# A change to a kernel

A Trainium2 kernel in raw Bass. Each change is traced through the code before it is run; then its result is given, and at the end why.

## The inputs

The reference program's inputs, by name, type and shape:

~~~text
x: float32 [32, 128, 128]
cond_1024: float32 [32, 128]
L0_cond_weight: float32 [128, 128]
L0_attn_W_qkv: float32 [128, 3072]
L0_attn_W_out: float32 [1024, 128]
L0_cond2_W_f: float32 [128, 128]
L0_cond2_b_f: float32 [128]
L0_cond2_W_i: float32 [128, 128]
L0_cond2_b_i: float32 [128]
L0_cond2_W_h: float32 [128, 128]
L0_cond2_b_h: float32 [128]
L0_ffn_cn_w1: float32 [128, 128]
L0_ffn_cn_b1: float32 [128]
L0_ffn_cn_w2: float32 [128, 64]
L0_ffn_cn_b2: float32 [64]
L0_ffn_cn_w3: float32 [64, 32]
L0_ffn_cn_b3: float32 [32]
L0_ffn_cn_w4: float32 [32, 1]
L0_ffn_cn_b4: float32 [1]
L0_ffn_gc_w1: float32 [128, 64]
L0_ffn_gc_b1: float32 [64]
L0_ffn_gc_w2: float32 [64, 32]
L0_ffn_gc_b2: float32 [32]
L0_ffn_gc_w3: float32 [32, 1]
L0_ffn_gc_b3: float32 [1]
L0_ffn_adaptive_range: float32 [1]
L1_cond_gate_w: float32 [384, 4]
L1_cond_gate_b: float32 [4]
L1_cond_time_w: float32 [128, 8]
L1_cond_time_b: float32 [8]
L1_cond_ew1: float32 [4, 128, 512]
L1_cond_eb1: float32 [4, 512]
L1_cond_ew2: float32 [4, 512, 128]
L1_cond_eb2: float32 [4, 128]
L1_cond_sw1: float32 [128, 512]
L1_cond_sb1: float32 [512]
L1_cond_sw2: float32 [512, 128]
L1_cond_sb2: float32 [128]
L1_attn_Wq: float32 [128, 128]
L1_attn_bq: float32 [128]
L1_attn_Wk: float32 [128, 128]
L1_attn_bk: float32 [128]
L1_attn_Wv: float32 [128, 128]
L1_attn_bv: float32 [128]
L1_attn_gamma: float32 [128]
L1_attn_beta: float32 [128]
L1_cond2_base_layer: float32 [128, 128]
L1_cond2_w1: float32 [128, 128]
L1_cond2_b1: float32 [128]
L1_cond2_w2: float32 [128, 2048]
L1_cond2_b2: float32 [2048]
L1_cond2_ln_g: float32 [128]
L1_cond2_ln_b: float32 [128]
L1_ffn_slot_init: float32 [64, 128]
L1_ffn_w1: float32 [256, 64]
L1_ffn_b1: float32 [64]
L1_ffn_w2: float32 [64, 64]
L1_ffn_b2: float32 [64]
L1_ffn_tau: float32 [1]
L1_ffn_Wih: float32 [384, 128]
L1_ffn_Whh: float32 [384, 128]
L1_ffn_bih: float32 [384]
L1_ffn_bhh: float32 [384]
L1_ffn_wq: float32 [128, 32]
L1_ffn_bq: float32 [32]
L1_ffn_wk: float32 [128, 32]
L1_ffn_bk: float32 [32]
L1_ffn_wv: float32 [128, 128]
L1_ffn_bv: float32 [128]
L1_ffn_ln_g: float32 [128]
L1_ffn_ln_b: float32 [128]
L1_ffn_wvp: float32 [128, 128]
L1_ffn_bvp: float32 [128]
L1_ffn_wo: float32 [128, 128]
L1_ffn_bo: float32 [128]
~~~

## The kernel

This version passes the check below. Parts that the changes do not touch are left out, as marked.

~~~python
from contextlib import ExitStack
import numpy as np
import concourse.bass as bass
from concourse import mybir
F32 = mybir.dt.float32
F32R = mybir.dt.float32r
ALU = mybir.AluOpType
ACTF = mybir.ActivationFunctionType
AX = mybir.AxisListType
B, T, D = 32, 128, 128
# ... lines 11 to 17 stand in the diff
    ("gw1", 64), ("gw2", 32), ("gw3", 128), ("gb1", 1), ("gb2", 1), ("gb3", 1), ("ar", 1), ("twist", 128),
    ("gatew", 12), ("gateb", 4), ("timew", 8), ("timeb", 8), ("lower", 16),
    ("ew1", 2048), ("eb1", 16), ("ew2", 2048), ("eb2", 4), ("sw1", 512), ("sb1", 4), ("sw2", 512), ("sb2", 1),
    ("aq", 128), ("bq", 1), ("ak", 128), ("bk", 1), ("av", 128), ("bv", 128), ("gamma", 1), ("beta", 1),
# ... lines 22 to 28 left out
OFF, _at = {}, 0
for _n, _c in COLS:
    OFF[_n] = (_at, _c)
    _at += _c
WIDE = _at
FIRST = OFF["condT"][0]
# ... lines 35 to 37 left out
    def wait_ge(self, sem, value):
        if value > self.met.get(sem.num, 0):
            self.eng.wait_ge(sem, value)
            self.met[sem.num] = value
def build(nc, xT_d, w_d, out_d):
    ctx = ExitStack()
    with ctx:
        def sb(name, shape, dt=F32):
            return ctx.enter_context(nc.sbuf_tensor(name, shape, dt))
        def signal(name):
            return ctx.enter_context(nc.semaphore(name))
        PB = [ctx.enter_context(nc.psum_tensor(f"PB{i}", [128, 512], F32)) for i in range(8)]
        W = sb("W", [128, WIDE - FIRST])
        XF = sb("XF", [128, N])
        HF = sb("HF", [128, N])
        XT = sb("XT", [128, N])
# ... lines 54 to 56 left out
        W1 = scope.enter_context(nc.sbuf_tensor("W1", [128, FIRST], F32))
        def w(name, rows=128, a=0, b=None):
            o, c = OFF[name]
            b = c if b is None else b
            if o < FIRST:
                return W1[0:rows, o + a:o + b]
            return W[0:rows, o - FIRST + a:o - FIRST + b]
        taken = [0]
        def sm(cols):
            a = taken[0]
            taken[0] += cols
            assert taken[0] <= 1600
            return small[:, a:a + cols]
        area = {}
        def scratch(label, cols, rcols=0):
            area["AR"] = scope.enter_context(nc.sbuf_tensor(f"AR_{label}", [128, cols], F32))
            area["RR"] = scope.enter_context(nc.sbuf_tensor(f"RR_{label}", [128, rcols], F32R)) if rcols else None
            area["a"], area["r"], area["cols"], area["rcols"] = 0, 0, cols, rcols
        def ar(cols):
            a = area["a"]
            area["a"] += cols
            assert area["a"] <= area["cols"], area
            return area["AR"][:, a:a + cols]
        def rr(cols):
            a = area["r"]
            area["r"] += cols
            assert area["r"] <= area["rcols"], area
            return area["RR"][:, a:a + cols]
        pe, act, dve, pool, sp = Lane(nc.tensor), Lane(nc.scalar), Lane(nc.vector), Lane(nc.gpsimd), Lane(nc.sync)
        CH = 8
        def cs(tile, c, n=512):
            return tile[:, c * n:(c + 1) * n]
# ... lines 89 to 92 left out
        def over(ap, axis, shape):
            return ap.unsqueeze(axis).broadcast_to(shape)
        ident = w("ident")
# ... lines 96 to 102 stand in the diff
        nc.sync.dma_start(W[:, 0:o_s - FIRST], w_d[:, FIRST:o_s]).then_inc(s_w[1], 16)
        nc.sync.dma_start(W1[:, 0:o_v], w_d[:, 0:o_v]).then_inc(s_w[0], 16)
        load_x(0)
        nc.sync.dma_start(W1[:, o_v:FIRST], w_d[:, o_v:FIRST]).then_inc(s_w[2], 16)
        for i in range(1, 4):
# ... lines 108 to 175 stand in the diff
            return PB[5 + through[(kind, i)] % 3]
        def pe_drained(kind, i):
            n = through[(kind, i)]
            if n >= 3:
                pe.wait_ge(*drained[n - 3])
        def pe_pair3(out, lh, ll, rh, rl):
# ... lines 182 to 212 stand in the diff
            pe_drained("u", c)
            nc.tensor.matmul(bank("u", c)[:, 0:256], w("w0"), xs, start=True, stop=True).then_inc(s_u, 1)
        def dve_uf(c):
            dve.wait_ge(s_set, 4)
            dve.wait_ge(s_u, c + 1)
# ... lines 218 to 228 stand in the diff
            pool.wait_ge(s_x[c // 4], 16)
            pool.wait_ge(s_set, 1)
            pool.wait_ge(s_u, c)
# ... lines 232 to 294 stand in the diff
                e = nc.scalar.activation(SS[r][:, hl], SS[r][:, hl], ACTF.Exp, bias=mx[r][:, h:h + 1], scale=-1.0, accum_out=rc[r][:, h:h + 1])
# ... lines 296 to 304 stand in the diff
        def pe_T(u):
            pe.wait_ge(s_wc, 16)
            pe.wait_ge(s_pt, u)
# ... lines 308 to 337 stand in the diff
                pe.wait_ge(s_wl, 16)
                pe.wait_ge(s_y, 4 * c + 4)
                pe_drained(kind, c)
                nc.tensor.matmul(bank(kind, c)[:, :], w(("wfT", "wiT", "whT")[i]), cs(XF, c), start=True, stop=True).then_inc(s_gp, 1)
        def act_gated(c, i):
            if i == 0:
                act.wait_ge(s_set, 6)
                act.wait_ge(s_gd, (c - 1) * NGD + GFIN)
                act.wait_ge(s_gp, 3 * c + 1)
                nc.scalar.activation(FG, bank("f", c)[:, :], ACTF.Exp, bias=nbf, scale=-1.0).then_inc(s_fe, 1)
            if i == 1:
                act.wait_ge(s_gp, 3 * c + 2)
                nc.scalar.activation(IG, bank("i", c)[:, :], ACTF.Exp, bias=nbi, scale=-1.0).then_inc(s_ie, 1)
        def dve_gated(c, i):
            o, p = c * NGD, c * NGL
            bls = [slice(b * 128, (b + 1) * 128) for b in range(4)]
            qs = [slice(c * 512 + b * 128, c * 512 + (b + 1) * 128) for b in range(4)]
            if i == 2:
                dve.wait_ge(s_gp, 3 * c + 3)
                nc.vector.tensor_scalar(cs(HF, c), bank("h", c)[:, :], w("bh"), None, ALU.add).then_inc(s_gd, 1)
            if i == 3:
                dve.wait_ge(s_fe, c + 1)
                nc.vector.tensor_scalar(FG, FG, 1e22, 1.0, ALU.min, ALU.add).then_inc(s_gd, 1)
                dve.wait_ge(s_ie, c + 1)
                nc.vector.tensor_scalar(IG, IG, 1e22, 1.0, ALU.min, ALU.add).then_inc(s_gd, 1)
                dve.wait_ge(s_gd, o + GB)
                nc.vector.scalar_tensor_tensor(SM, FG, 1e-8, IG, ALU.mult, ALU.mult).then_inc(s_gd, 1)
            if 5 <= i < 9:
                bl = bls[i - 5]
                dve.wait_ge(s_gl, p + PI)
                nc.vector.reciprocal(SM[:, bl], SM[:, bl]).then_inc(s_gd, 1)
            if i == 10:
                dve.wait_ge(s_gl, p + PIN)
                nc.vector.tensor_scalar(IG, IG, 1e-8, None, ALU.add).then_inc(s_gd, 1)
            if i == 11:
                dve.wait_ge(s_const, 4)
                dve.wait_ge(s_gd, o + GTF)
# ... lines 375 to 377 left out
                sc.then_inc(s_gd, 1)
            if i == 12:
# ... lines 380 to 382 left out
                sc.then_inc(s_gd, 1)
            if i == 13:
                for bl in bls:
                    sc = nc.vector.tensor_tensor_scan(FG[:, bl], ones, SM[:, bl], 0.0, ALU.mult, ALU.add)
                sc.then_inc(s_gd, 1)
            if i == 14:
                dve.wait_ge(s_gd, o + GADD)
# ... lines 390 to 392 left out
                st.then_inc(s_gd, 1)
                dve.wait_ge(s_gd, o + GFIN)
                nc.vector.tensor_reduce(gctx[:, 4 * c:4 * c + 4], v4(cs(HF, c)), AX.X, ALU.add).then_inc(s_gd, 1)
        def pool_gated(c, i):
            o, p = c * NGD, c * NGL
            if i == 4:
                pool.wait_ge(s_gd, o + GSUM)
                nc.gpsimd.tensor_tensor(SM, SM, FG, ALU.add).then_inc(s_gl, 1)
                pool.wait_ge(s_gl, p + PF)
                nc.gpsimd.tensor_tensor(SM, SM, IG, ALU.add).then_inc(s_gl, 1)
            if i == 9:
                pool.wait_ge(s_gd, o + GR)
                nc.gpsimd.tensor_tensor(IG, IG, SM, ALU.mult).then_inc(s_gl, 1)
                nc.gpsimd.tensor_tensor(FG, FG, SM, ALU.mult).then_inc(s_gl, 1)
            if i == 10:
                pool.wait_ge(s_gl, p + PFN)
                nc.gpsimd.tensor_tensor(SM, cs(HF, c), FG, ALU.mult).then_inc(s_gl, 1)
            if i == 11:
                pool.wait_ge(s_gl, p + PNI)
                pool.wait_ge(s_gd, o + GREV)
                nc.gpsimd.tensor_tensor(SM, SM, FG, ALU.mult).then_inc(s_gl, 1)
        def pe_context(a, b, i, out, r):
            n = b - a
            pe.wait_ge(s_gd, (b // 4 - 1) * NGD + GRED)
            pe.wait_ge(s_cxa, r + i)
            if i == 0:
                nc.tensor.matmul(out[0:64, 0:n], w("gw1"), gctx[:, a:b], start=True, stop=True).then_inc(s_cx, 1)
            if i == 1:
                nc.tensor.matmul(out[0:32, 0:n], w("gw2", 64), g1[0:64, a:b], start=True, stop=True).then_inc(s_cx, 1)
            if i == 2:
                nc.tensor.matmul(out[:, 0:n], w("gw3", 32), g2[0:32, a:b], start=True, stop=True).then_inc(s_cx, 1)
        def act_context(a, b, i, out, m):
            n = b - a
            act.wait_ge(s_cx, m + i + 1)
            if i == 0:
                nc.scalar.activation(g1[0:64, a:b], out[0:64, 0:n], ACTF.Gelu, bias=w("gb1", 64), scale=1.0 / 128).then_inc(s_cxa, 1)
            if i == 1:
                nc.scalar.activation(g2[0:32, a:b], out[0:32, 0:n], ACTF.Gelu, bias=w("gb2", 32)).then_inc(s_cxa, 1)
            if i == 2:
                act.wait_ge(s_set, 7)
                nc.scalar.activation(gfT[:, a:b], out[:, 0:n], ACTF.Tanh, bias=b4h, scale=0.5).then_inc(s_cxa, 1)
                if a == 0:
                    nc.scalar.activation(sil, w("condT"), ACTF.Tanh, scale=0.5).then_inc(s_cxa, 1)
        def dve_context(a, b, r):
            dve.wait_ge(s_set, 8)
            dve.wait_ge(s_cxa, r + 3)
            nc.vector.tensor_scalar(cB[:, a:b], gfT[:, a:b], ar07, 0.1, ALU.mult, ALU.add).then_inc(s_cxd, 1)
            if a == 0:
                dve.wait_ge(s_cxa, 4)
                nc.vector.tensor_scalar(sil, sil, 0.5, 0.5, ALU.mult, ALU.add).then_inc(s_cxd, 1)
                dve.wait_ge(s_cxd, 2)
                nc.vector.tensor_tensor(sil, sil, w("condT"), ALU.mult).then_inc(s_cxd, 1)
        def gate_step(s):
            c, i = divmod(s - 20, 16)
            return (c, i) if 0 <= c < 7 and i < 15 else None
# ... lines 448 to 509 stand in the diff
            dve.wait_ge(s_set, 1)
            nc.vector.tensor_tensor(ys2, ysT, ysT, ALU.mult).then_inc(s_set, 1)
            dve.wait_ge(s_wq, 16)
# ... lines 513 to 546 stand in the diff
            nc.gpsimd.memset(c_eps8, 1e-8).then_inc(s_const, 1)
            nc.gpsimd.memset(c_eps5, 1e-5).then_inc(s_const, 1)
# ... lines 549 to 562 stand in the diff
        pool_attend()
        scope.close()
        scratch("s3", 4096, 18432)
        later = ExitStack()
        ctx.callback(later.close)
        HR = later.enter_context(nc.sbuf_tensor("HR", [128, 4096], F32, side="right"))
        EH1, EL1, EH2, EL2 = rr(2048), rr(2048), rr(2048), rr(2048)
        SH1, SL1, SH2, SL2 = rr(512), rr(512), rr(512), rr(512)
        XH, XL = [rr(512) for _ in range(3)], [rr(512) for _ in range(3)]
        HH = [rr(512) for _ in range(5)]
        HL = [rr(512) for _ in range(5)]
        ar03, b4h2 = sm(1), sm(1)
        H1 = [ar(1024) for _ in range(4)]
        H2 = [HR[:, i * 512:(i + 1) * 512] for i in range(4)]
        H3 = [HR[:, i * 512:(i + 1) * 512] for i in range(4, 8)]
        hs, ws, psm, agg = sm(32), sm(32), sm(32), sm(96)
        R = 32
        aeT, hT, mhalf = sm(32), sm(32), sm(4)
        dg = sm(128)
        st6, mv6, r6 = sm(6), sm(2), sm(1)
        G4 = [cs(H1[p], s) for p in range(2) for s in range(2)]
        YT = [cs(H1[2], s) for s in range(2)]
        sc, tmod, lg, wbc = sm(4), sm(8), sm(4), sm(128)
        s1, cmp1, cmp2, rank = sm(1), sm(16), sm(16), sm(4)
# ... lines 587 to 642 left out
        def pe_couple(p, y, st):
            m = 4 * y + p
            S = cs(HF, p, 1024)
            if st == 0:
                for s in range(2):
                    if y == 0:
                        pe.wait_ge(s_gd, (2 * p + s) * NGD + GFIN)
# ... lines 650 to 660 left out
                    mm = nc.tensor.matmul(bank3(("h2", m))[64 * s:64 * s + 64, :], w("cw2"), cs(H1[p], s), start=True, stop=True)
# ... lines 662 to 671 left out
        def act_couple(p, y, st):
# ... lines 673 to 677 left out
            if st == 0:
                for s in range(2):
                    act.wait_ge(s_h1, 2 * m + s + 1)
                    nc.scalar.activation(cs(H1[p], s), bank3(("h1", m, s))[:, :], ACTF.Gelu, bias=w("cb1")).then_inc(s_g1, 1)
                    if y == 0:
                        act.wait_ge(s_tw, 2 * p + s + 1)
                        nc.scalar.activation(cs(Tw, s), bank3(("tw", m, s))[:, :], ACTF.Copy).then_inc(s_twc, 1)
# ... lines 685 to 690 left out
            if st == 3:
                act.wait_ge(s_set3, 1)
                for s in range(2):
                    act.wait_ge(s_h4, 2 * m + s + 1)
                    nc.scalar.activation(cs(H1[p], s), bank3(("h4", m, s))[:, :], ACTF.Tanh, bias=b4h2, scale=0.5).then_inc(s_tn, 1)
# ... lines 696 to 778 left out
        SPLITS = [(SH2, SL2, "sw2", 0), (SH1, SL1, "sw1", 0)] + [(EH2, EL2, "ew2", k) for k in (3, 2, 1, 0)] + [(EH1, EL1, "ew1", k) for k in (3, 2, 1, 0)]
        def act_split(i):
            hi, lo, name, k = SPLITS[i]
            nc.scalar.activation(cs(hi, k), cs(w(name), k), ACTF.Copy).then_inc(s_sph, 1)
        def pool_split(i):
            hi, lo, name, k = SPLITS[i]
# ... lines 785 to 921 left out
        def dve_gating(i):
            v = nc.vector
            s_, l_, m_, r_ = sc[0:R, :], lg[0:R, :], s1[0:R, :], rank[0:R, :]
            c1, c2 = cmp1[0:R, :].rearrange("p (a b) -> p a b", a=4), cmp2[0:R, :].rearrange("p (a b) -> p a b", a=4)
            if i == 0:
                dve.wait_ge(s_ag, 8)
                v.tensor_tensor(agg[:, 32:64], hs, psm, ALU.add).then_inc(s_gt, 1)
# ... lines 929 to 934 left out
            if i == 1:
# ... lines 936 to 939 left out
                v.tensor_tensor(l_, PB[6][0:R, 0:4], w("gateb", R), ALU.add).then_inc(s_gt, 1)
                dve.wait_ge(s_gt, 8)
                v.tensor_tensor(l_, l_, tmod[0:R, 0:4], ALU.mult).then_inc(s_gt, 1)
                dve.wait_ge(s_gt, 9)
                v.tensor_tensor(l_, l_, tmod[0:R, 4:8], ALU.add).then_inc(s_gt, 1)
            if i == 2:
                dve.wait_ge(s_gt, 10)
                v.tensor_reduce(m_, l_, AX.X, ALU.max).then_inc(s_gt, 1)
                dve.wait_ge(s_gt, 11)
                v.tensor_scalar(l_, l_, m_, None, ALU.subtract).then_inc(s_gt, 1)
            if i == 3:
# ... lines 951 to 953 left out
                v.reciprocal(m_, m_).then_inc(s_gt, 1)
# ... lines 955 to 968 left out
            if i == 5:
# ... lines 970 to 976 left out
                v.reciprocal(m_, m_).then_inc(s_gt, 1)
# ... lines 978 to 985 left out
        def sp_spread(hi, lo, order, dst, sem):
# ... lines 987 to 998 left out
        def dve_query(c, QT, QH, QL):
# ... lines 1000 to 1004 left out
            nc.vector.scalar_tensor_tensor(QL, QT, nisq8, QH, ALU.mult, ALU.subtract).then_inc(s_qd, 1)
# ... lines 1006 to 1024 left out
        def dve_key_lo(c, KT, KTH, KTL):
            dve.wait_ge(s_kx, 4 * c + 3)
            nc.vector.tensor_tensor(KTL, KT, KTH, ALU.subtract).then_inc(s_kx, 1)
# ... lines 1028 to 1035 left out
        def pe_layers():
            for i in range(3):
                pe_gated(7, i)
            pe.wait_ge(s_max, 4 * U)
            pe.wait_ge(s_pt, U)
            for t in range(19):
                for p, y, st in turn_steps(t):
                    if p == 3:
                        pe_adapt(t)
                        if 4 <= t < 7:
                            pe_drained3(("ctx", t - 4))
                            pe_context(24, 32, t - 4, bank3(("ctx", t - 4)), 4)
# ... lines 1048 to 1064 left out
                        pe_down(n - 1, k)
                    if (n, k) in GATING:
                        pe_gating(GATING[(n, k)])
# ... lines 1068 to 1074 stand in the diff
                    act_part(1)
                for p, y, st in turn_steps(t):
                    if p == 3:
                        act_adapt(t)
                        if 4 <= t < 7:
                            act_context(24, 32, t - 4, bank3(("ctx", t - 4)), 3)
# ... lines 1081 to 1096 left out
        def dve_layers():
            nc.vector.tensor_scalar(b4h2, w("cb4"), 0.5, None, ALU.mult).then_inc(s_set3, 1)
            nc.vector.tensor_scalar(ar03, w("ar"), 0.3, None, ALU.mult).then_inc(s_set3, 1)
            dve_gated(7, 2)
            for t in range(19):
# ... lines 1102 to 1106 left out
                for p in range(4):
# ... lines 1108 to 1110 left out
                    if p == 3:
                        dve_adapt(t)
                        if t == 6:
                            dve_context(24, 32, 4)
# ... lines 1115 to 1117 left out
            for n in range(NJ + 1):
                for c in parts_before(n):
                    dve_part(c)
                for k in range(4):
# ... lines 1122 to 1136 left out
                    if n:
                        dve_down(n - 1, k)
                    if (n, k) in GATING:
# ... lines 1140 to 1146 stand in the diff
                for p, y, st in turn_steps(t):
                    if p == 3:
                        pool_adapt(t)
# ... lines 1150 to 1173 left out
        scratch("s5", 12432, 9216)
        QT, KT, KMB = ar(512), ar(512), ar(512)
        X2 = [ar(512) for _ in range(2)]
        VT = [ar(128) for _ in range(2)]
# ... lines 1178 to 1180 left out
        LN = [ar(512) for _ in range(2)]
# ... lines 1182 to 1268 left out
        def dve_max5(u):
# ... lines 1270 to 1272 left out
            for h in range(4):
                hl = slice(h * 128, (h + 1) * 128)
                nc.vector.tensor_tensor_reduce(SS5[r][:, hl], PB[u % 2][:, hl], w("mask"), 1.0, 3.0e38, ALU.add, ALU.min,
                                               mx5[r][:, h:h + 1]).then_inc(s_mx5, 1)
        def act_exp5(u):
            r = u % 6
            for h in range(4):
                hl = slice(h * 128, (h + 1) * 128)
# ... lines 1281 to 1283 left out
        def pe_T5(u):
            pe.wait_ge(s_cp5, u)
            pe.wait_ge(s_ex5, u + 1)
            for h in range(4):
                hl = slice(h * 128, (h + 1) * 128)
# ... lines 1289 to 1304 left out
        def dve_norm5(q):
            c, b, n = q // 4, q % 4, 7 * q
            o3 = PB[2 + q % 2][:, 0:144].rearrange("p (h v) -> p h v", h=16)
            r, sl = rc5[q % 2], cs(LN[c % 2], b, 128)
# ... lines 1309 to 1384 left out
        def pe_factors(i):
# ... lines 1386 to 1392 left out
            else:
                hh = i - 1
# ... lines 1395 to 1408 left out
        def pe_finish(c, i):
# ... lines 1410 to 1414 left out
                    mm = nc.tensor.transpose(bank5(("T", c))[:, b * 128:(b + 1) * 128], cs(LN[c % 2], b, 128), ident)
# ... lines 1416 to 1422 left out
            if i == 6:
                hh = c // 4
# ... lines 1425 to 1438 left out
        def dve_finish(c, i):
            q0 = 4 * c
            if i == 1:
                dve.wait_ge(s_fl, 3 * c + 3)
                for b in range(4):
                    sl = cs(LN[c % 2], b, 128)
# ... lines 1445 to 1448 left out
                nc.vector.scalar_tensor_tensor(cs(XF, c), bank5(("T", c))[:, :], w("gamma"), cs(XF, c), ALU.mult, ALU.add).then_inc(s_fd, 1)
# ... lines 1450 to 1608 left out
        def b4(ap):
# ... lines 1610 to 1697 left out
        def dve_route(c, part):
            i, lg7 = c % 2, bank7(("lg", c))[:, 0:256]
            if part == 0:
# ... lines 1701 to 1706 left out
                for b in range(4):
                    sl = slice(b * 64, (b + 1) * 64)
# ... lines 1709 to 1712 left out
            if part == 1:
# ... lines 1714 to 1716 left out
                for b in range(4):
                    sl = slice(b * 64, (b + 1) * 64)
# ... lines 1719 to 1785 left out
                    mm = nc.tensor.matmul(bank7(("pv", n))[:, pairs[p]], SI[:, pairs[p]], VV[:, pairs[p]], start=True, stop=True)
# ... lines 1787 to 1850 left out
        def dve_slots(n, i):
# ... lines 1852 to 1855 left out
            if i == 3:
                for hf in range(2):
                    b3 = bank7(("si", n, hf))[:, 0:258].rearrange("p (q d) -> p q d", d=129)
# ... lines 1859 to 1873 left out
            if i == 7:
                dve.wait_ge(la, 4)
                nc.vector.tensor_tensor(v8(SN), slot8, v8(T3), ALU.subtract).then_inc(ld, 1)
# ... lines 1877 to 1888 left out
            if i == 10:
                dve.wait_ge(la, 10)
                nc.vector.reciprocal(sm7, sm7).then_inc(ld, 1)
# ... lines 1892 to 1896 left out
                    nc.vector.scalar_tensor_tensor(T1[:, pairs[p]], bank7(("pv", n))[:, pairs[p]], sm7[:, p:p + 1], T1[:, pairs[p]],
                                                   ALU.mult, ALU.add).then_inc(ld, 1)
# ... lines 1899 to 1904 left out
            if i == 12:
                dve.wait_ge(s_ll[n], 2)
                for p in range(4):
                    nc.vector.tensor_scalar(T1[:, pairs[p]], T1[:, pairs[p]], mv7[:, 2 * p:2 * p + 1], rs7[:, p:p + 1],
                                            ALU.subtract, ALU.mult).then_inc(ld, 1)
# ... lines 1910 to 1940 left out
        def act_last():
# ... lines 1942 to 1945 left out
            nc.scalar.activation(wvo, bank7("vo")[:, 0:128], ACTF.Copy).then_inc(s_s7a, 1)
# ... lines 1947 to 1951 left out
        def dve_last():
# ... lines 1953 to 1960 left out
            nc.vector.reciprocal(tinv, tinv).then_inc(s_s7d, 1)
# ... lines 1962 to 1976 left out
        def pool_last():
# ... lines 1978 to 1983 left out
            for c in range(CH):
                nc.gpsimd.tensor_tensor(v4(cs(XT, c)), v4(cs(XT, c)), over(w("bo"), 1, [128, 4, 128]), ALU.add).then_inc(s_s7p, 1)
# ... lines 1986 to 1988 left out
        def sp_last():
            for c in range(CH):
                sp.wait_ge(s_ld[c // 2], 36 + 2 * (c % 2))
                nc.sync.dma_start(out_d[4 * c:4 * c + 4, :, :].rearrange("b t d -> t b d"), v4(cs(XT, c))).then_inc(s_out, 16)
# ... lines 1993 to 1998 left out
def pack(inp):
    f = np.float32
    wide = np.zeros((128, WIDE), f)
    def put(name, a):
        o, c = OFF[name]
        a = np.asarray(a)
        assert a.shape[1] == c, (name, a.shape)
        wide[0:a.shape[0], o:o + c] = a
    def col(name, a):
        put(name, np.asarray(a).reshape(-1, 1))
    def row(name, a, rows=128):
        a = np.asarray(a).reshape(1, -1)
        put(name, np.broadcast_to(a, (rows, a.shape[1])))
    def blocks(a, n):
        a = np.asarray(a)
        return a.reshape(n, 128, a.shape[-1]).transpose(1, 0, 2).reshape(128, -1)
    put("condT", np.asarray(inp["cond_1024"]).T)
    put("w0", inp["L0_cond_weight"])
    put("ident", np.eye(128, dtype=f))
# ... lines 2018 to 2025 stand in the diff
        col(f"b{n}", inp[f"L0_cond2_b_{k}"])
    for k in (1, 2):
        put(f"cw{k}", inp[f"L0_ffn_cn_w{k}"])
# ... lines 2029 to 2045 left out
    row("gb3", inp["L0_ffn_gc_b3"])
    row("ar", inp["L0_ffn_adaptive_range"])
# ... lines 2048 to 2127 left out
~~~

## The check

Each version is built for the chip and then run in the instruction-level simulator with its race detector on. The run must end, and the outputs must be finite and agree with the reference within bounds. A version can fail by a data race, a semaphore race, a deadlock, NaN or inf, wrong values, a read of memory that it has not written, or a refusal by the build. The simulator fills memory that was never written with NaN and refuses most reads of bytes that still belong to an earlier tile. The race detector takes semaphore waits and drains, with what follows from them, as order. Queue order serves between TensorE's matmuls and transposes, except in the row-tile case below; on another engine it does not order a compute instruction's write after an earlier compute instruction's read, whatever the distance. It also counts as data races, when nothing orders them, two engines on one PSUM bank and 32-partition quadrant, reads included; two matmuls from different row tiles of one tiling mode into one bank and quadrant; and two Pool instructions in which different Q7 cores both read or both write the same 16 partitions, the cores being counted from each operand's start partition. A wait on an engine's compute instruction covers its earlier compute instructions. Most reads of SBUF or PSUM bytes last written under another tensor's name are refused, padding included.

## Change 1, to the kernel above

~~~diff
--- before.py
+++ after.py
@@ -11,7 +11,7 @@
 N = B * T
 NEG = -1e30
 COLS = [
-    ("wqT", 1024), ("wkT", 1024), ("w0", 128), ("wvT", 1024), ("wout", 1024),
+    ("wq", 1024), ("wk", 1024), ("w0", 128), ("wv", 1024), ("wout", 1024),
     ("condT", 32), ("ident", 128), ("mask", 128),
     ("wfT", 128), ("wiT", 128), ("whT", 128), ("bf", 1), ("bi", 1), ("bh", 1),
     ("cw1", 128), ("cw2", 64), ("cw3", 64), ("cw4", 256), ("cb1", 1), ("cb2", 1), ("cb3", 1), ("cb4", 1),
@@ -96,7 +96,7 @@
         s_w = [signal(f"load_w{i}") for i in range(4)]
         s_x = [signal(f"load_x{i}") for i in range(4)]
         s_out = signal("stored")
-        o_v = OFF["wvT"][0]
+        o_v = OFF["wv"][0]
         o_s = OFF["wfT"][0]
         def load_x(i):
             nc.sync.dma_start(XF[:, i * 1024:(i + 1) * 1024], xT_d[:, i * 1024:(i + 1) * 1024]).then_inc(s_x[i], 16)
@@ -108,68 +108,74 @@
             load_x(i)
         nc.sync.dma_start(W[:, o_s - FIRST:WIDE - FIRST], w_d[:, o_s:WIDE]).then_inc(s_w[3], 16)
         s_wq, s_wc, s_wv, s_wl = s_w
-        scratch("s1", 1664, 15360)
+        scratch("s1", 8832, 7168)
         GS = scope.enter_context(nc.sbuf_tensor("GS", [128, 1536], F32))
         pads = sm(8)
         taken[0] = 0
         c_eps8, c_eps5 = sm(1), sm(1)
         taken[0] = 8
         ones = sm(128)
-        AH, AL = rr(2048), rr(2048)
-        BH, BL = rr(2048), rr(2048)
+        QWH, QWL, KWH, KWL, VWH, VWL = [rr(1024) for _ in range(6)]
         ysT, ys2, dT, nbf, nbi = sm(32), sm(32), sm(32), sm(1), sm(1)
         w2 = ar(128)
         NCH = 16
         xs, uf = ar(256), ar(256)
         UH, UL = [rr(256) for _ in range(2)], [rr(256) for _ in range(2)]
-        KH = [rr(1024).rearrange("p (h b j) -> p h b j", h=4, b=2) for _ in range(3)]
-        KL = [rr(1024).rearrange("p (h b j) -> p h b j", h=4, b=2) for _ in range(3)]
-        VP = [cs(XT, i) for i in range(8)] + [ar(512) for _ in range(2)]
-        SS = [W1[:, i * 512:(i + 1) * 512] for i in range(4)] + [w("wvT", 128, 0, 512)]
-        PT = [w("wvT", 128, 512, 1024), w("wout", 128, 0, 512)]
-        mx = [sm(4) for _ in range(5)]
-        rc = [sm(4) for _ in range(5)]
+        QK = [[ar(512) for _ in range(2)] for _ in range(3)]
+        VP = [cs(XT, i) for i in range(4)]
+        SS = [cs(w(x), i) for x in ("wq", "wk", "wv") for i in range(2)]
+        PT = [ar(512) for _ in range(4)]
+        OT = [ar(1024) for _ in range(2)]
+        mx = [sm(4) for _ in range(6)]
+        rc = [sm(4) for _ in range(6)]
         FG, IG, SM = GS[:, 0:512], GS[:, 512:1024], GS[:, 1024:1536]
         gctx = sm(32)
         g1, g2, cB, ar07, b4h, gfT, sil = sm(32), sm(32), sm(32), sm(1), sm(1), sm(32), sm(32)
         U = 8 * NCH
+        NV = U // 2
         s_const = signal("consts")
         s_set = signal("small_setup")
-        s_prod, s_prod_hi, s_prod_lo = signal("prod"), signal("prod_hi"), signal("prod_lo")
+        s_wh, s_wlo = signal("weights_hi"), signal("weights_lo")
         s_dem = signal("demod")
         s_xs, s_u, s_uf, s_uh, s_ul = signal("xs"), signal("u"), signal("uf"), signal("uh"), signal("ul")
-        s_k, s_kh, s_kl = signal("k"), signal("kh"), signal("kl")
+        s_k, s_qk = signal("qk_mm"), signal("qk")
         s_v, s_vp = signal("v"), signal("vp")
         s_S, s_max, s_exp, s_rc, s_nrm = signal("S"), signal("max"), signal("exp"), signal("rc"), signal("nrm")
-        s_T, s_pt, s_pv, s_y = signal("T"), signal("pt"), signal("pv"), signal("y")
+        s_T, s_pt, s_pv, s_ot = signal("T"), signal("pt"), signal("pv"), signal("ot")
+        s_ym, s_y = signal("y_mm"), signal("y")
         s_gp, s_fe, s_ie = signal("gate_proj"), signal("gate_f"), signal("gate_i")
         s_gd, s_gl = signal("gate_dve"), signal("gate_pool")
         s_cx, s_cxa, s_cxd = signal("ctx_mm"), signal("ctx_act"), signal("ctx_dve")
         HC, GA, GB, GSUM, GR, GTF, GREV, GCUM, GADD, GFIN, GRED, NGD = 1, 2, 3, 4, 8, 9, 10, 11, 12, 13, 14, 14
         PF, PI, PIN, PFN, PNI, PSC, NGL = 1, 2, 3, 4, 5, 6, 6
-        def unit(u):
-            return u // 8, u % 8 // 2, u % 2
+        def split(v):
+            return v // 4, v % 4
         through, drained = {}, {}
         def passes(kind, i, sem, value):
             through[(kind, i)] = len(through)
             drained[len(drained)] = (sem, value)
         passes("u", 0, s_uf, 1)
-        for n in range(3):
-            passes("k", n, s_kl, n + 1)
-        for u in range(4):
-            passes("v", u, s_vp, u + 1)
-        for s in range(U + 4):
-            if s + 3 < U:
-                passes("k", s + 3, s_kl, s + 4)
-            if s % 8 == 0 and s // 8 + 1 < NCH:
-                passes("u", s // 8 + 1, s_uf, s // 8 + 2)
-            if s + 4 < U:
-                passes("v", s + 4, s_vp, s + 5)
-            c, i = divmod(s - 20, 16)
-            if 0 <= c < 7 and i < 3:
-                passes("fih"[i], c, *((s_fe, c + 1), (s_ie, c + 1), (s_gd, c * NGD + HC))[i])
-            if s > U:
-                passes("ctx", s - U - 1, s_cxa, s - U)
+        for n in range(4):
+            passes("k", n, s_qk, n + 1)
+        passes("v", 0, s_vp, 1)
+        for v in range(NV + 2):
+            for pr in range(2):
+                if v + 2 < NV:
+                    passes("k", 2 * v + 4 + pr, s_qk, 2 * v + 5 + pr)
+                if pr == 0 and v % 4 == 0 and v // 4 + 1 < NCH:
+                    passes("u", v // 4 + 1, s_uf, v // 4 + 2)
+            if v + 1 < NV:
+                passes("v", v + 1, s_vp, v + 2)
+            if v >= 3 and v % 2:
+                passes("y", (v - 3) // 2, s_y, (v - 3) // 2 + 1)
+            if 0 <= v - 1 < NV:
+                passes("o", v - 1, s_ot, v)
+            for s in (2 * v, 2 * v + 1):
+                c, i = divmod(s - 20, 16)
+                if 0 <= c < 7 and i < 3:
+                    passes("fih"[i], c, *((s_fe, c + 1), (s_ie, c + 1), (s_gd, c * NGD + HC))[i])
+                if s > U:
+                    passes("ctx", s - U - 1, s_cxa, s - U)
         for i in range(3):
             passes("fih"[i], 7, *((s_fe, 8), (s_ie, 8), (s_gd, 7 * NGD + HC))[i])
         def bank(kind, i):
@@ -182,31 +188,15 @@
             nc.tensor.matmul(out, lh, rh, start=True, stop=False)
             nc.tensor.matmul(out, ll, rh, start=False, stop=False)
             return nc.tensor.matmul(out, lh, rl, start=False, stop=True)
-        def pe_products(lhs, rhs, r):
-            for s in range(2):
-                for hf in range(2):
-                    k = 2 * s + hf
-                    pe.wait_ge(s_prod_lo, 4 * (r - 1) + k + 1)
-                    for f in range(4):
-                        fo = 4 * hf + f
-                        mm = nc.tensor.matmul(PB[k][:, f * 128:(f + 1) * 128], w(lhs, 128, fo * 128, (fo + 1) * 128)[64 * s:64 * s + 64, :],
-                                              w(rhs, 128, fo * 128, (fo + 1) * 128)[64 * s:64 * s + 64, :], start=True, stop=True)
-                    mm.then_inc(s_prod, 1)
-        def prod_views(hi, lo, k):
-            s, hf = k // 2, k % 2
-            h_ = hi.rearrange("p (f s j) -> p f s j", f=8, s=2)[:, 4 * hf:4 * hf + 4, s, :]
-            l_ = lo.rearrange("p (f s j) -> p f s j", f=8, s=2)[:, 4 * hf:4 * hf + 4, s, :]
-            return h_, l_, PB[k][:, :].rearrange("p (f j) -> p f j", f=4)
-        def act_products(hi, lo, scale, r):
-            for k in range(4):
-                h_, l_, b3 = prod_views(hi, lo, k)
-                act.wait_ge(s_prod, 4 * r + k + 1)
-                nc.scalar.activation(h_, b3, ACTF.Copy, scale=scale).then_inc(s_prod_hi, 1)
-        def dve_products(hi, lo, scale, r):
-            for k in range(4):
-                h_, l_, b3 = prod_views(hi, lo, k)
-                dve.wait_ge(s_prod_hi, 4 * r + k + 1)
-                nc.vector.scalar_tensor_tensor(l_, b3, scale, h_, ALU.mult, ALU.subtract).then_inc(s_prod_lo, 1)
+        WEIGHTS = [(h, *x) for h in range(2) for x in (("wq", QWH, QWL, -0.125), ("wk", KWH, KWL, 1.0), ("wv", VWH, VWL, 1.0))]
+        def act_weights(i):
+            h, name, hi, lo, scale = WEIGHTS[i]
+            act.wait_ge(s_wv if name == "wv" else s_wq, 16)
+            nc.scalar.activation(cs(hi, h), cs(w(name), h), ACTF.Copy, scale=scale).then_inc(s_wh, 1)
+        def dve_weights(i):
+            h, name, hi, lo, scale = WEIGHTS[i]
+            dve.wait_ge(s_wh, i + 1)
+            nc.vector.scalar_tensor_tensor(cs(lo, h), cs(w(name), h), scale, cs(hi, h), ALU.mult, ALU.subtract).then_inc(s_wlo, 1)
         def pe_u(c):
             pe.wait_ge(s_wq, 16)
             pe.wait_ge(s_xs, c + 1)
@@ -218,11 +208,11 @@
             nc.vector.tensor_tensor(uf.rearrange("p (b t) -> p b t", b=2), bank("u", c)[:, 0:256].rearrange("p (b t) -> p b t", b=2),
                                     over(dT[:, 2 * c:2 * c + 2], 2, [128, 2, 128]), ALU.mult).then_inc(s_uf, 1)
         def act_uh(c):
-            act.wait_ge(s_S, 8 * (c - 1))
+            act.wait_ge(s_v, 4 * (c - 1))
             act.wait_ge(s_uf, c + 1)
             nc.scalar.activation(UH[c % 2], uf, ACTF.Copy).then_inc(s_uh, 1)
         def dve_ul(c):
-            dve.wait_ge(s_S, 8 * (c - 1))
+            dve.wait_ge(s_v, 4 * (c - 1))
             dve.wait_ge(s_uh, c + 1)
             nc.vector.tensor_tensor(UL[c % 2], uf, UH[c % 2], ALU.subtract).then_inc(s_ul, 1)
         def pool_xs(c):
@@ -232,63 +222,56 @@
             nc.gpsimd.tensor_tensor(xs.rearrange("p (b t) -> p b t", b=2), XF[:, c * 256:(c + 1) * 256].rearrange("p (b t) -> p b t", b=2),
                                     over(ysT[:, 2 * c:2 * c + 2], 2, [128, 2, 128]), ALU.mult).then_inc(s_xs, 1)
         def pe_k(n):
-            G, half = n // 2, n % 2
-            c, g = G // 4, G % 4
-            pe.wait_ge(s_prod_lo, 4)
+            v, pr = divmod(n, 2)
+            c, g = split(v)
+            o = (2 * g + pr) * 128
+            pe.wait_ge(s_wlo, 3 * (g // 2) + 2)
             pe.wait_ge(s_ul, c + 1)
             pe_drained("k", n)
-            for h in range(2):
-                o = (4 * g + 2 * half + h) * 128
-                mm = pe_pair3(bank("k", n)[:, h * 256:(h + 1) * 256], AH[:, o:o + 128], AL[:, o:o + 128], UH[c % 2], UL[c % 2])
-            mm.then_inc(s_k, 1)
-        def k_views(n):
-            G, half = n // 2, n % 2
-            hs = slice(2 * half, 2 * half + 2)
-            return KH[G % 3][:, hs, :, :], KL[G % 3][:, hs, :, :], bank("k", n)[:, :].rearrange("p (h b j) -> p h b j", h=2, b=2)
-        def act_kh(n):
-            kh, kl, b4 = k_views(n)
-            act.wait_ge(s_S, 2 * (n // 2) - 4)
-            act.wait_ge(s_k, n + 1)
-            nc.scalar.activation(kh, b4, ACTF.Copy).then_inc(s_kh, 1)
-        def dve_kl(n):
-            kh, kl, b4 = k_views(n)
-            dve.wait_ge(s_S, 2 * (n // 2) - 4)
-            dve.wait_ge(s_kh, n + 1)
-            nc.vector.tensor_tensor(kl, b4, kh, ALU.subtract).then_inc(s_kl, 1)
-        def pe_v(u):
-            c, g, b = unit(u)
-            sl, bl = slice(g * 512, (g + 1) * 512), slice(b * 128, (b + 1) * 128)
-            pe.wait_ge(s_prod_lo, 8)
+            pe_pair3(bank("k", n)[:, 0:256], QWH[:, o:o + 128], QWL[:, o:o + 128], UH[c % 2], UL[c % 2])
+            pe_pair3(bank("k", n)[:, 256:512], KWH[:, o:o + 128], KWL[:, o:o + 128], UH[c % 2], UL[c % 2]).then_inc(s_k, 1)
+        def dve_qk(n):
+            v, pr = divmod(n, 2)
+            dve.wait_ge(s_S, 2 * (v - 3) + 2)
+            dve.wait_ge(s_k, n + 1)
+            nc.vector.tensor_copy(QK[v % 3][pr], bank("k", n)[:, :]).then_inc(s_qk, 1)
+        def pe_v(v):
+            c, g = split(v)
+            sl = slice(g * 256, (g + 1) * 256)
+            pe.wait_ge(s_wlo, 3 * (g // 2) + 3)
             pe.wait_ge(s_ul, c + 1)
-            pe_drained("v", u)
-            pe_pair3(bank("v", u)[:, :], UH[c % 2][:, bl], UL[c % 2][:, bl], BH[:, sl], BL[:, sl]).then_inc(s_v, 1)
-        def act_vp(u):
-            act.wait_ge(s_pv, u - 9)
-            act.wait_ge(s_v, u + 1)
-            nc.scalar.activation(VP[u % 10], bank("v", u)[:, :], ACTF.Copy).then_inc(s_vp, 1)
+            pe_drained("v", v)
+            for b in range(2):
+                bl = slice(b * 128, (b + 1) * 128)
+                mm = pe_pair3(bank("v", v)[:, b * 256:(b + 1) * 256], UH[c % 2][:, bl], UL[c % 2][:, bl], VWH[:, sl], VWL[:, sl])
+            mm.then_inc(s_v, 1)
+        def act_vp(v):
+            act.wait_ge(s_pv, v - 3)
+            act.wait_ge(s_v, v + 1)
+            nc.scalar.activation(VP[v % 4], bank("v", v)[:, :], ACTF.Copy).then_inc(s_vp, 1)
+        def score(u, h):
+            return PB[2 * (u % 2) + h % 2][:, h // 2 * 128:h // 2 * 128 + 128]
         def pe_S(u):
-            c, g, b = unit(u)
-            G, bl = 4 * c + g, slice(b * 128, (b + 1) * 128)
-            pe.wait_ge(s_ul, c + 1)
-            pe.wait_ge(s_kl, 2 * G + 2)
-            if u < 2:
-                pe.wait_ge(s_prod_lo, 8)
+            v, b = divmod(u, 2)
+            pe.wait_ge(s_qk, 2 * v + 2)
             pe.wait_ge(s_max, 4 * (u - 1))
-            pe_pair3(PB[u % 2][:, :].rearrange("p (h j) -> p h j", h=4), UH[c % 2][:, bl], UL[c % 2][:, bl],
-                     KH[G % 3][:, :, b, :], KL[G % 3][:, :, b, :]).then_inc(s_S, 1)
+            for h in range(4):
+                r = slice(64 * (h % 2), 64 * (h % 2) + 64)
+                qk = QK[v % 3][h // 2]
+                mm = nc.tensor.matmul(score(u, h), qk[r, b * 128:b * 128 + 128], qk[r, 256 + b * 128:256 + b * 128 + 128], start=True, stop=True)
+            mm.then_inc(s_S, 1)
         def dve_max(u):
-            r = u % 5
+            r = u % 6
             dve.wait_ge(s_wc, 16)
-            dve.wait_ge(s_prod, 8)
-            dve.wait_ge(s_T, u - 4)
+            dve.wait_ge(s_T, u - 5)
             dve.wait_ge(s_S, u + 1)
             for h in range(4):
                 hl = slice(h * 128, (h + 1) * 128)
-                nc.vector.tensor_tensor_reduce(SS[r][:, hl], PB[u % 2][:, hl], w("mask"), 1.0, 3.0e38, ALU.add, ALU.min,
+                nc.vector.tensor_tensor_reduce(SS[r][:, hl], score(u, h), w("mask"), 1.0, 3.0e38, ALU.add, ALU.min,
                                                mx[r][:, h:h + 1]).then_inc(s_max, 1)
         def act_exp(u):
-            r = u % 5
-            act.wait_ge(s_nrm, u - 4)
+            r = u % 6
+            act.wait_ge(s_nrm, u - 5)
             for h in range(4):
                 hl = slice(h * 128, (h + 1) * 128)
                 act.wait_ge(s_max, 4 * u + h + 1)
@@ -296,9 +279,9 @@
             e.then_inc(s_exp, 1)
         def dve_rc(u):
             dve.wait_ge(s_exp, u + 1)
-            nc.vector.reciprocal(rc[u % 5], rc[u % 5]).then_inc(s_rc, 1)
+            nc.vector.reciprocal(rc[u % 6], rc[u % 6]).then_inc(s_rc, 1)
         def pool_nrm(u):
-            r = u % 5
+            r = u % 6
             s3 = SS[r].rearrange("p (h j) -> p h j", h=4)
             pool.wait_ge(s_rc, u + 1)
             nc.gpsimd.tensor_tensor(s3, s3, over(rc[r], 2, [128, 4, 128]), ALU.mult).then_inc(s_nrm, 1)
@@ -308,30 +291,41 @@
             pe.wait_ge(s_nrm, u + 1)
             for h in range(4):
                 hl = slice(h * 128, (h + 1) * 128)
-                mm = nc.tensor.transpose(PB[4][:, hl], SS[u % 5][:, hl], ident)
+                mm = nc.tensor.transpose(PB[4][:, hl], SS[u % 6][:, hl], ident)
             mm.then_inc(s_T, 1)
         def act_pt(u):
-            act.wait_ge(s_pv, u - 1)
+            act.wait_ge(s_pv, u // 2 - 1)
             act.wait_ge(s_T, u + 1)
-            nc.scalar.activation(PT[u % 2], PB[4][:, :], ACTF.Copy).then_inc(s_pt, 1)
-        def pe_PV(u):
-            c, g, b = unit(u)
-            pe.wait_ge(s_vp, u + 1)
-            if c:
-                pe.wait_ge(s_y, 2 * (c - 1) + b + 1)
-            else:
-                pe.wait_ge(s_prod_lo, 8)
-            pe.wait_ge(s_pt, u + 1)
-            for h in range(4):
-                hl = slice(h * 128, (h + 1) * 128)
-                mm = nc.tensor.matmul(PB[2 + b][:, 0:128], VP[u % 10][:, hl], PT[u % 2][:, hl], start=(g, h) == (0, 0), stop=(g, h) == (3, 3))
+            nc.scalar.activation(PT[u % 4], PB[4][:, :], ACTF.Copy).then_inc(s_pt, 1)
+        def pe_PV(v):
+            pe.wait_ge(s_vp, v + 1)
+            pe_drained("o", v)
+            pe.wait_ge(s_pt, 2 * v + 2)
+            for pr in range(2):
+                for b in range(2):
+                    for hh in range(2):
+                        h, o = 2 * pr + hh, (2 * pr + b) * 128
+                        mm = nc.tensor.matmul(bank("o", v)[64 * hh:64 * hh + 64, o:o + 128], VP[v % 4][:, b * 256 + h * 64:b * 256 + h * 64 + 64],
+                                              PT[(2 * v + b) % 4][:, h * 128:(h + 1) * 128], start=True, stop=True)
             mm.then_inc(s_pv, 1)
-        def dve_y(u):
-            c, g, b = unit(u)
-            q = slice((2 * c + b) * 128, (2 * c + b + 1) * 128)
+        def dve_ot(v):
+            dve.wait_ge(s_ym, v // 2 - 1)
+            dve.wait_ge(s_pv, v + 1)
+            nc.vector.tensor_copy(cs(OT[v // 2 % 2], v % 2), bank("o", v)[:, :]).then_inc(s_ot, 1)
+        def pe_y(j):
+            pe.wait_ge(s_wv, 16)
+            pe_drained("y", j)
+            pe.wait_ge(s_ot, 2 * j + 2)
+            for p in range(4):
+                o = (4 * (j % 2) + p) * 128
+                mm = nc.tensor.matmul(bank("y", j)[:, 0:256], w("wout", 128, o, o + 128), cs(OT[j % 2], p, 256), start=p == 0, stop=p == 3)
+            mm.then_inc(s_ym, 1)
+        def dve_y(j):
+            c = j // 2
+            q = slice(c * 256, (c + 1) * 256)
             dve.wait_ge(s_xs, c + 1)
-            dve.wait_ge(s_pv, u + 1)
-            nc.vector.tensor_tensor(XF[:, q], PB[2 + b][:, 0:128], XF[:, q], ALU.add).then_inc(s_y, 1)
+            dve.wait_ge(s_ym, j + 1)
+            nc.vector.tensor_tensor(XF[:, q], bank("y", j)[:, 0:256], XF[:, q], ALU.add).then_inc(s_y, 1)
         def pe_gated(c, i):
             if i < 3:
                 kind = "fih"[i]
@@ -448,62 +442,62 @@
         def pe_attend():
             pe.wait_ge(s_set, 3)
             nc.tensor.matmul(PB[6][:, 0:32], w2, ys2, start=True, stop=True).then_inc(s_dem, 1)
-            pe.wait_ge(s_wq, 16)
-            pe_products("wkT", "wqT", 0)
             pe_u(0)
-            pe.wait_ge(s_wv, 16)
-            pe_products("wvT", "wout", 1)
             pe.wait_ge(s_dem, 2)
-            for n in range(3):
+            for n in range(4):
                 pe_k(n)
-            for u in range(4):
-                pe_v(u)
-            for s in range(U + 4):
-                c, j = s // 8, s % 8
-                if s < U:
-                    pe_S(s)
-                if 0 <= s - 3 < U:
-                    pe_T(s - 3)
-                if s + 3 < U:
-                    pe_k(s + 3)
-                if j == 0 and c + 1 < NCH:
-                    pe_u(c + 1)
-                if s + 4 < U:
-                    pe_v(s + 4)
-                if 0 <= s - 4 < U:
-                    pe_PV(s - 4)
-                if gate_step(s):
-                    pe_gated(*gate_step(s))
-                if s > U:
-                    pe_drained("ctx", s - U - 1)
-                    pe_context(0, 24, s - U - 1, bank("ctx", s - U - 1), 0)
+            pe_v(0)
+            for v in range(NV + 2):
+                for b in range(2):
+                    if v < NV:
+                        pe_S(2 * v + b)
+                for b in range(2):
+                    if v + 2 < NV:
+                        pe_k(2 * v + 4 + b)
+                    if b == 0 and v % 4 == 0 and v // 4 + 1 < NCH:
+                        pe_u(v // 4 + 1)
+                    if b == 1 and v + 1 < NV:
+                        pe_v(v + 1)
+                    if 0 <= v - 1 < NV:
+                        pe_T(2 * v - 2 + b)
+                if v >= 3 and v % 2:
+                    pe_y((v - 3) // 2)
+                if 0 <= v - 1 < NV:
+                    pe_PV(v - 1)
+                for s in (2 * v, 2 * v + 1):
+                    if gate_step(s):
+                        pe_gated(*gate_step(s))
+                    if s > U:
+                        pe_drained("ctx", s - U - 1)
+                        pe_context(0, 24, s - U - 1, bank("ctx", s - U - 1), 0)
         def act_attend():
             act.wait_ge(s_const, 2)
             act.wait_ge(s_dem, 1)
             nc.scalar.activation(dT, PB[6][:, 0:32], ACTF.Sqrt, bias=c_eps8).then_inc(s_dem, 1)
-            act_products(AH, AL, -0.125, 0)
+            act_weights(0)
+            act_weights(1)
             act_uh(0)
-            act_products(BH, BL, 1.0, 1)
-            for n in range(3):
-                act_kh(n)
-            for u in range(4):
-                act_vp(u)
-            for s in range(U + 4):
-                c, j = s // 8, s % 8
-                if 0 <= s - 3 < U:
-                    act_pt(s - 3)
-                if s + 3 < U:
-                    act_kh(s + 3)
-                if s < U:
-                    act_exp(s)
-                if j == 0 and c + 1 < NCH:
-                    act_uh(c + 1)
-                if s + 4 < U:
-                    act_vp(s + 4)
-                if gate_step(s):
-                    act_gated(*gate_step(s))
-                if s > U:
-                    act_context(0, 24, s - U - 1, bank("ctx", s - U - 1), 0)
+            for i in range(2, 6):
+                act_weights(i)
+            act_vp(0)
+            for v in range(NV + 2):
+                if v < NV:
+                    act_exp(2 * v)
+                if 0 <= v - 1 < NV:
+                    act_pt(2 * v - 2)
+                if v % 4 == 0 and v // 4 + 1 < NCH:
+                    act_uh(v // 4 + 1)
+                if v + 1 < NV:
+                    act_vp(v + 1)
+                if 0 <= v - 1 < NV:
+                    act_pt(2 * v - 1)
+                if v < NV:
+                    act_exp(2 * v + 1)
+                for s in (2 * v, 2 * v + 1):
+                    if gate_step(s):
+                        act_gated(*gate_step(s))
+                    if s > U:
+                        act_context(0, 24, s - U - 1, bank("ctx", s - U - 1), 0)
         def dve_attend():
             dve.wait_ge(s_wc, 16)
             nc.vector.tensor_scalar(ysT, w("condT"), float(np.float32(1.0) / np.sqrt(np.float32(128))), None, ALU.mult).then_inc(s_set, 1)
@@ -513,34 +507,43 @@
             nc.vector.tensor_tensor(w2, w("w0"), w("w0"), ALU.mult).then_inc(s_set, 1)
             dve.wait_ge(s_dem, 2)
             nc.vector.reciprocal(dT, dT).then_inc(s_set, 1)
-            dve_products(AH, AL, -0.125, 0)
+            dve_weights(0)
             dve_uf(0)
+            dve_weights(1)
             dve_ul(0)
-            dve_products(BH, BL, 1.0, 1)
-            for n in range(3):
-                dve_kl(n)
-            dve.wait_ge(s_wl, 16)
-            nc.vector.tensor_scalar(nbf, w("bf"), -1.0, None, ALU.mult).then_inc(s_set, 1)
-            nc.vector.tensor_scalar(nbi, w("bi"), -1.0, None, ALU.mult).then_inc(s_set, 1)
-            nc.vector.tensor_scalar(b4h, w("gb3"), 0.5, None, ALU.mult).then_inc(s_set, 1)
-            nc.vector.tensor_scalar(ar07, w("ar"), 0.7, None, ALU.mult).then_inc(s_set, 1)
-            for s in range(U + 4):
-                c, j = s // 8, s % 8
-                if s < U:
-                    dve_max(s)
-                if 0 <= s - 1 < U:
-                    dve_rc(s - 1)
-                if s + 3 < U:
-                    dve_kl(s + 3)
-                if j == 0 and c + 1 < NCH:
-                    dve_uf(c + 1)
-                    dve_ul(c + 1)
-                if 0 <= s - 4 < U and unit(s - 4)[1] == 3:
-                    dve_y(s - 4)
-                if gate_step(s):
-                    dve_gated(*gate_step(s))
-                if s == U + 3:
-                    dve_context(0, 24, 0)
+            for i in range(2, 6):
+                dve_weights(i)
+                if i < 4:
+                    dve_qk(i - 2)
+            dve_qk(2)
+            dve_qk(3)
+            for v in range(NV + 2):
+                if 0 <= v - 2 < NV:
+                    dve_ot(v - 2)
+                for b in range(2):
+                    if v < NV:
+                        dve_max(2 * v + b)
+                    if b == 1 and v < NV:
+                        dve_rc(2 * v)
+                    if v + 2 < NV:
+                        dve_qk(2 * v + 4 + b)
+                    if b == 0 and v % 4 == 0 and v // 4 + 1 < NCH:
+                        dve_uf(v // 4 + 1)
+                        dve_ul(v // 4 + 1)
+                if v < NV:
+                    dve_rc(2 * v + 1)
+                if v >= 3 and v % 2:
+                    dve_y((v - 3) // 2)
+                for s in (2 * v, 2 * v + 1):
+                    if gate_step(s):
+                        dve_gated(*gate_step(s))
+                if v == 4:
+                    dve.wait_ge(s_wl, 16)
+                    nc.vector.tensor_scalar(nbf, w("bf"), -1.0, None, ALU.mult).then_inc(s_set, 1)
+                    nc.vector.tensor_scalar(nbi, w("bi"), -1.0, None, ALU.mult).then_inc(s_set, 1)
+                    nc.vector.tensor_scalar(b4h, w("gb3"), 0.5, None, ALU.mult).then_inc(s_set, 1)
+                    nc.vector.tensor_scalar(ar07, w("ar"), 0.7, None, ALU.mult).then_inc(s_set, 1)
+            dve_context(0, 24, 0)
         def pool_attend():
             nc.gpsimd.memset(pads, 0.0).then_inc(s_const, 1)
             pool.wait_ge(s_const, 1)
@@ -549,14 +552,14 @@
             nc.gpsimd.memset(ones, 1.0).then_inc(s_const, 1)
             pool_xs(0)
             pool_xs(1)
-            for s in range(U + 4):
-                c, j = s // 8, s % 8
-                if 0 <= s - 1 < U:
-                    pool_nrm(s - 1)
-                if j == 5 and c + 2 < NCH:
-                    pool_xs(c + 2)
-                if gate_step(s):
-                    pool_gated(*gate_step(s))
+            for v in range(NV + 2):
+                for s in (2 * v, 2 * v + 1):
+                    if s < U:
+                        pool_nrm(s)
+                    if s % 8 == 5 and s // 8 + 2 < NCH:
+                        pool_xs(s // 8 + 2)
+                    if gate_step(s):
+                        pool_gated(*gate_step(s))
         pe_attend()
         act_attend()
         dve_attend()
@@ -1068,7 +1071,7 @@
         def act_layers():
             for i in range(2):
                 act_gated(7, i)
-            act.wait_ge(s_pv, U)
+            act.wait_ge(s_pv, NV)
             for t in range(19):
                 if t == 17:
                     act_part(0)
@@ -1140,7 +1143,7 @@
                         dve_gating(GATING[(n, k)])
         def pool_layers():
             nc.gpsimd.memset(mhalf, -0.5).then_inc(s_adl, 1)
-            pool.wait_ge(s_pv, U)
+            pool.wait_ge(s_pv, NV)
             for t in range(19):
                 for i in gate7_steps(t):
                     pool_gated(7, i)
@@ -2018,8 +2021,8 @@
     i, j = np.arange(128)[:, None], np.arange(128)[None, :]
     put("mask", np.where(j > i, f(-NEG), f(0)))
     wqkv = np.asarray(inp["L0_attn_W_qkv"])
-    for n, o in (("wqT", 0), ("wkT", 1024), ("wvT", 2048)):
-        put(n, wqkv[:, o:o + 1024].reshape(128, 8, 128).transpose(2, 1, 0).reshape(128, 1024))
+    for n, o in (("wq", 0), ("wk", 1024), ("wv", 2048)):
+        put(n, wqkv[:, o:o + 1024])
     put("wout", blocks(inp["L0_attn_W_out"], 8))
     for n, k in (("f", "f"), ("i", "i"), ("h", "h")):
         put(f"w{n}T", np.asarray(inp[f"L0_cond2_W_{k}"]).T)
~~~

### Trace

1. Hunks in order.
   - COLS and `o_v`: `wqT/wkT/wvT` become `wq/wk/wv`, with equal widths.
   - Setup: scratch s1 goes from 1664+15360 to 8832+7168 columns. New QW/KW/VW splits, QK, a 4-slot VP, 6 SS slots, 4 PT slots and OT, new semaphores and a new `passes` order on PB[5..7].
   - Products are replaced by `act_weights`/`dve_weights`.
   - `act_uh`/`dve_ul` now wait on `s_v`.
   - K/V/S/max/exp: scores move to PB[0..3], SS has 6 slots.
   - PV is per group, with new `dve_ot` and `pe_y` and a rewritten `dve_y`.
   - The four attend loops are rewritten. Layer waits use `NV`. `pack` stores plain weights.

2. Allocation. The `ar` uses are 128+512+3072+2048+2048 = 7808 ≤ 8832. The `rr` uses are 6·1024+4·256 = 7168, exact. The scope shrinks by 1024 columns, and `sm` grows by 8. Six semaphores go and six come, so no budget grows materially.

3. Bank rotation. `passes` gives u0, k0..k3, v0 the indices 0..5, and `pe_attend` issues that same order. In the loop both give k, u (v%4==0), k, v, y, o, then gates and ctx. At v=0, k4 is index 6 and waits for k2 (`s_qk` 3), which `dve_qk(2)` supplies in the prologue. At v=64 come o63 and ctx0, and at v=65 y31, ctx1, ctx2, so f7 waits for y31 (`s_y` 32). The orders agree.

4. Can the rotation close a cycle? Middle trip v=12: the preceding passes are y4, o10, h0. Then k28 waits y4 (DVE at v=11), u4 waits o10 (`dve_ot(10)` opens DVE v=12), k29 waits h0 (DVE v=11) and v13 waits k28 (`dve_qk(28)`, before `dve_uf`). o11 waits u4, drained by `dve_uf(4)`. At v=11, after f and i, k26 waits o9, k27 waits f and v12 waits i, which ACT finished at v=10. ACT takes `act_pt(2v-2)` before `act_vp(v+1)`, and PE issues T(2v-2) before V(v+1) and T(2v-1) after it. No wait points backwards.

5. Softmax loop. T(2v-1) needs nrm(2v-1), hence rc(2v-1) at the end of DVE trip v-1, hence exp(2v-1) at the end of ACT trip v-1, which needs `act_pt(2v-3)` from T(2v-3), issued by PE in v-1. Pool's gate 11 waits for DVE's gate 11 in the same trip, and that DVE step needs only earlier Pool steps. It runs.

6. SS overwrites raw weights: is each half split first? `dve_max(0)` writes wq half 0. S(0) waits `s_qk` 2, and k0 waited `s_wlo` 2. `dve_max(1)` writes wq half 1, read by `dve_weights(3)`. DVE order is weights 2, qk0, weights 3, qk1, so `s_qk` 2, passed by S before `s_S` 2, covers it. `dve_max(3)` writes wk half 1, and S(3) waits `s_qk` 4, after weights 4 and 5. ACT's reads are behind `s_wh`, which DVE waited on. Slots 4 and 5 follow likewise. This closes by waits, not by queue distance.

7. Weight readiness. WEIGHTS runs q, k, v of half 0, then of half 1. k with g<2 needs 2, and g≥2 needs 5. V needs 3 or 6. `wout` and `wv` arrive under `s_wv`, on which `pe_y` and `act_weights` wait.

8. Row tiles. `pe_S` uses rows 0:64 for even heads and 64:128 for odd heads. `score` gives bank 2(u%2)+h%2, so the row tiles never share a bank. The Trainium skill's PSUM page makes different row tiles in one bank a collision. Here heads 0,2 sit in bank 0 and heads 1,3 in bank 1. S(u+2) waits `s_max` 4(u+1), so DVE has left those banks. The single increment on head 3 suffices, since the skill's tensor engine page says concurrent matmuls complete in program order.

9. PV writes partitions 64hh at columns (2pr+b)·128 with K=128: all 512 columns and both halves. These are column tiles on disjoint partitions. Each is a single-matmul group, so clearing `has_written` loses no partial sum. In "k" and "v" the first group is finished before the second one starts. y accumulates four blocks with start only on p=0.

10. Buffer reuse.
    - QK[v%3]: waits `s_S` 2(v-3)+2, all of group v-3.
    - VP[v%4]: `s_pv` v-3 means PV(v-4) is done.
    - PT[u%4]: `s_pv` u//2-1 covers u-4.
    - OT: `s_ym` v//2-1 covers y two earlier.
    - SS/mx: `s_T` u-5. rc: `s_nrm` u-5.
    - UH/UL: `s_v` 4(c-1) covers V, and the earlier k as well.
    - uf: `dve_uf(c)` waits `s_u` c+1, and PE had passed `s_ul` c in `pe_k` before.

11. XF. y(2c) and y(2c+1) both update the same 256 columns on DVE. Is the second ordered after the first? More than three passes lie between them on PE, so some `pe_drained` waited `s_y` 2c+1 before y(2c+1) was issued. DVE waits on that matmul through `s_ym`. Closed. `pe_gated` waits `s_y` 4c+4: j runs 4c..4c+3 over 512 columns, so the count still fits.

12. Arithmetic. Q and K land as [feature, token] and heads occupy 64-row halves. -0.125 sits on the Q weights. V is [token, 4·64]. PT is [key, query]. OT block p of pair j matches `wout` block 4(j%2)+p. `pack` now stores plain columns, matching lhsT for Q/K and rhs for V.

13. Scope hand-over. `pe_y(31)` reads OT and `wout` at v=65, after PV(63), so `s_pv` 64 does not cover it. ACT, however, has passed `s_cx` 3 in `act_context`, and pe_context 2 comes after y31. DVE follows by `s_cxa` 3. OT (columns 9984..12032) lies under EH2/EL2, and `wout` lies under H1 and the start of EH1. ACT writes EH2 and the printed parts of H1. `pool_split`'s wait is left out. It needs ACT's hi part, so it would be ordered behind that. Pool's other early writes in layers are not all printed.

14. GS now sits at 20224..21760 from the scope base, under HL[0..3] instead of HL[2..4]. Chunk 7 gates still use it in the layers. HL writers are left out. XH/XL and HH lie below it, untouched. Nothing printed shows an early HL write.

15. Setup values. nbf..ar07 move to v=4 on DVE, and `s_set` still counts 5..8. The first consumer is ACT at v=10, with `s_set` 6. PB[6], read by the Sqrt, is reused by k0 only after `s_dem` 2.

16. No printed line gives a failure. The riskiest access is the SS write over raw weights, closed by S waiting on `s_qk` placed after `dve_weights(3)` and, for the later slots, after weights 4 and 5. The residual risk is the unprinted layer code around the shifted scope (steps 13 and 14). The forecast is that it passes.

Verdict before the run: it passes the check (chance of passing: 77 in 100).

### Result

The version passed the check. It also gave the right result on a Trainium2 chip.

## Why change 1 passed

A near version failed with a data race:

~~~text
RaceCondition: Single-core race (core 0)
WRITE(HR) without proper synchronization with prior op READ(GS) which is Pool instruction #197, but this WRITE is only synchronized with Pool instructions through #195.
Prior Instruction I-11004 :  PL TensorTensor wait:S[gate_dve]>=102 out=[dt.float32@GS_set+1024:[[1536, 128], [1, 512]]] in=[dt.float32@GS_set+1024:[[1536, 128], [1, 512]], dt.float32@GS_set:[[1536, 128], [1, 512]]] op=AluOpType.add  update:S[gate_pool]++1
[cut]
~~~

From that version to this one:

~~~diff
--- before.py
+++ after.py
@@ -109,5 +109,5 @@
         nc.sync.dma_start(W[:, o_s - FIRST:WIDE - FIRST], w_d[:, o_s:WIDE]).then_inc(s_w[3], 16)
         s_wq, s_wc, s_wv, s_wl = s_w
-        scratch("s1", 11904, 7168)
+        scratch("s1", 8832, 7168)
         GS = scope.enter_context(nc.sbuf_tensor("GS", [128, 1536], F32))
         pads = sm(8)
@@ -124,5 +124,5 @@
         QK = [[ar(512) for _ in range(2)] for _ in range(3)]
         VP = [cs(XT, i) for i in range(4)]
-        SS = [ar(512) for _ in range(6)]
+        SS = [cs(w(x), i) for x in ("wq", "wk", "wv") for i in range(2)]
         PT = [ar(512) for _ in range(4)]
         OT = [ar(1024) for _ in range(2)]
~~~

It could most easily have broken where chunk 7's gates still use `GS` after `scope.close()`, while the layers already write tensors placed over the same bytes.

From the scope base, `W1` takes 4224 columns. The near version's `scratch("s1", 11904, 7168)` then puts `GS` at 23296..24832. The s3 areas end at 4096 + 18432 = 22528, so that `GS` lies past them, where `HR` (`side="right"`) reached it.

The message's Pool add waits for `gate_dve` 102 = 7·14 + 4. It is the first add of `pool_gated(7, 4)`, `SM` plus `FG`. The `HR` write was ordered only through Pool #195, not #197. The message does not name the writer; likely it writes an `H2` or `H3` slice.

Here `scratch("s1", 8832, 7168)` puts `GS` at 20224..21760, wholly inside `RR_s3`, so the live `HR` cannot share its bytes. The 3072 columns saved are the six 512-column slots that `SS = [cs(w(x), i) ...]` now takes from raw weights. That reuse holds because S(0) and S(1) wait for `s_qk` 2, and `dve_qk(1)` follows `dve_weights(3)`. Later slots wait for `s_qk` 4 or more, after all splits.

The deciding rule, reused bytes need a wait or an explicit drain covering the last old access by a compute instruction (between TensorE's own matmuls and transposes queue order serves, row tiles apart), comes from the check and the message.

The trace in hindsight. The forecast was right. Step 6 decided the weight reuse, and its waits recount correctly.

One count in step 11 is false: between y(30) and y(31) exactly three passes lie (o62, o63, ctx0), not more than three. Its conclusion stands, since `pe_drained("ctx", 0)` waits for `s_y` 31 before `pe_y(31)`. Step 14 came nearest to the near version's fault and gave `GS` as 20224..21760, which is right. It tested only `HL`, `XH`/`XL` and `HH`, and never the printed `HR`. Its "HL[2..4]" for the old place is incomplete: the old `GS` at 21248..22784 also ran 256 columns past s3's end at 22528.

Steps 13 and 14 rested on left-out writers. The pass settles both doubts for this layout in the checker: `OT` and `wout` under s3, and `GS` under `HL[0..3]`. The separate chip run gave the right result.

To carry over. When a change resizes scratch in a scope that closes while one of its tensors is still in use, compute that tensor's new range and compare it with every later tensor, those allocated from the right side included. For each overlap, find the wait or explicit drain that covers the last old access.
